# A change to a kernel

A Trainium2 kernel in Tile. Each change is traced through the code before it is run; then its result is given, and at the end why.

## The inputs

The reference program's inputs, by name, type and shape:

~~~text
L0_attn_u: float32 [4, 1024, 256]
L0_attn_in_proj_w: float32 [1288, 256]
L0_attn_conv_w: float32 [768, 1, 4]
L0_attn_conv_b: float32 [768]
L0_attn_dt_bias: float32 [8]
L0_attn_A_log: float32 [3, 8]
L0_attn_D: float32 [8]
L0_attn_norm_w: float32 [512]
L0_attn_out_proj_w: float32 [256, 512]
L0_ffn_gate_w: float32 [8, 256]
L0_ffn_gate_b: float32 [8]
L0_ffn_w1: float32 [8, 256, 352]
L0_ffn_b1: float32 [8, 352]
L0_ffn_w3: float32 [8, 256, 352]
L0_ffn_b3: float32 [8, 352]
L0_ffn_w2: float32 [8, 352, 256]
L0_ffn_b2: float32 [8, 256]
L0_ffn_sw1: float32 [256, 352]
L0_ffn_sb1: float32 [352]
L0_ffn_sw3: float32 [256, 352]
L0_ffn_sb3: float32 [352]
L0_ffn_sw2: float32 [352, 256]
L0_ffn_sb2: float32 [256]
~~~

## The kernel

This version passes the check below. Parts that the changes do not touch are left out, as marked.

~~~python
from contextlib import ExitStack
import concourse.bass as bass
import concourse.tile as tile
from concourse import mybir
from concourse.masks import make_identity
from concourse._compat import with_exitstack
F32 = mybir.dt.float32
I32 = mybir.dt.int32
ENG = mybir.EngineType
AF = mybir.ActivationFunctionType
ALU = mybir.AluOpType
AX = mybir.AxisListType
PSUM = bass.MemoryType.PSUM
P = 128
D = 256
KD = D // P
# ... lines 17 to 26 left out
E = 8
H = 352
HCH = [(0, 128), (128, 128), (256, 96)]
T = 512
NSUB = T // P
# ... lines 32 to 34 left out
CUTS = (5, 7)
DX = D + 4
# ... lines 37 to 49 left out
def kernel_body(
    ctx: ExitStack,
    tc: tile.TileContext,
    u: bass.AP,
    in_wT: bass.AP,
    out_wT: bass.AP,
    gate_wT: bass.AP,
    cols: bass.AP,
    rows: bass.AP,
    w1: bass.AP,
    w3: bass.AP,
    w2: bass.AP,
    sw1: bass.AP,
    sw3: bass.AP,
    sw2: bass.AP,
    b2: bass.AP,
    out: bass.AP,
):
# ... lines 68 to 70 left out
    NTILE = B * NHALF
    NCHUNK = NTILE * NSUB
    NTOK = NTILE * T
    ROWS = NTOK + P
    NB = 2 * NTOK // P + E - 1
    EARLY = 2 * CUTS[0] * T // P - (E - 1)
    NS = NSUB * N_HEADS
    def pool_in(stack, name, bufs, **kw):
        return stack.enter_context(tc.tile_pool(name=name, bufs=bufs, **kw))
    const = pool_in(ctx, "const", 1)
    k1 = pool_in(ctx, "k1", 1)
    k2 = pool_in(ctx, "k2", 2)
    k3 = pool_in(ctx, "k3", 3)
    k4 = pool_in(ctx, "k4", 4)
    k6 = pool_in(ctx, "k6", 6)
    k12 = pool_in(ctx, "k12", 12)
    ps_m = pool_in(ctx, "ps_m", 3, space=PSUM)
    ps_h = pool_in(ctx, "ps_h", 2, space=PSUM)
    ps_p = pool_in(ctx, "ps_p", 2, space=PSUM)
    ps_z = pool_in(ctx, "ps_z", 1, space=PSUM)
    front, rest = ctx.enter_context(ExitStack()), ctx.enter_context(ExitStack())
    fx = [
        pool_in(front, "fx0", 1),
        pool_in(rest, "fx1", 1, side="right"),
    ]
    f1 = pool_in(front, "f1", 1)
    f2 = pool_in(rest, "f2", 2, side="right")
    f3 = pool_in(rest, "f3", 3, side="right")
    def bc(ap, shape):
        return ap.to_broadcast(shape)
    ctx.enter_context(tc.manual_schedule())
    pieces = []
    SLOT = 16.4
    def put(place, f, *args):
        pieces.append((place, len(pieces), f, args))
    def tokens(x, at):
# ... lines 107 to 112 left out
    def load_u(at):
        u_sb = f1.tile([P, NSUB, D], F32, tag="u", name=f"u_{at}")
        nc.sync.dma_start(out=u_sb, in_=tokens(u, at))
        u_tiles[at] = u_sb
    u_tiles[0] = f1.tile([P, NSUB, D], F32, tag="u", name="u_0")
    for i in range(NSUB):
        (nc.sync, nc.scalar)[i // 2].dma_start(out=u_tiles[0][:, i], in_=chunk_of(u, i))
    win = const.tile([P, KD, D_PROJ], F32, name="win")
    rows_sb = const.tile([P, R_ALL], F32, name="rows_sb")
    cols_sb = const.tile([P, C_ALL], F32, name="cols_sb")
    wout = const.tile([P, NYC, D], F32, name="wout")
    in_w = in_wT.rearrange("(k p) d -> p k d", p=P)
    def load_win(engine, c0, c1):
        engine.dma_start(out=win[:, :, c0:c1], in_=in_w[:, :, c0:c1])
# ... lines 127 to 129 left out
    nc.sync.dma_start(out=rows_sb, in_=rows.partition_broadcast(P))
# ... lines 131 to 140 left out
    ident = const.tile([P, P], F32, name="ident")
    make_identity(nc, ident)
    ones = const.tile([P, P], F32, name="ones")
    nc.gpsimd.memset(ones, 1.0)
    def triangle(name, base, step, channel):
        t = const.tile([P, P], F32, name=name)
        nc.gpsimd.affine_select(
            out=t, in_=ones, compare_op=ALU.is_ge, fill=0.0, base=base,
            pattern=[[step, P]], channel_multiplier=channel,
# ... lines 150 to 155 left out
    ident4 = const.tile(SH, F32, name="ident4")
    nc.gpsimd.tensor_copy(ident4, bc(ident.unsqueeze(1), SH))
    mhalf = const.tile([P, 1], F32, name="mhalf")
    nc.gpsimd.memset(mhalf, -0.5)
    ea = const.tile([P, N_SCALES, N_HEADS], F32, name="ea")
# ... lines 161 to 163 left out
    a_neg = const.tile([P, N_HEADS], F32, name="a_neg")
# ... lines 165 to 168 left out
    for i in range(2):
        t = const.tile([NS, P], F32, name=f"daT{i}")
        nc.gpsimd.memset(t[:, 0:1], 0.0)
        daT.append(t)
    lt = triangle("lt", -1, 1, -1)
    rank = const.tile([P, E], F32, name="rank")
    for e in range(E):
        nc.gpsimd.memset(rank[:, e : e + 1], float(E - e))
    def counting(name, n):
        i = const.tile([P, n], I32, name=name + "_i")
        nc.gpsimd.iota(i, pattern=[[1, n]], base=0, channel_multiplier=0)
        f = const.tile([P, n], F32, name=name)
        nc.gpsimd.tensor_copy(f, i)
        return f
    block_no = counting("block_no", NB)
    eoff = const.tile([P, E], F32, name="eoff")
    nc.gpsimd.tensor_scalar(eoff, block_no[:, :E], float(ROWS), None, ALU.mult)
    HG = 2 * H + E
    sw13 = const.tile([P, KD, HG], F32, name="sw13")
    sw2_sb = const.tile([P, HCK, D], F32, name="sw2_sb")
    w13 = const.tile([P, E, KD, 2, H], F32, name="w13")
    w2_sb = [None, None, const.tile([P, E, D], F32, name="w2_2")]
    nc.gpsimd.memset(w2_sb[2][H - 2 * P :], 0.0)
    def load_b2():
        nc.sync.dma_start(
            out=w2_sb[2][H - 2 * P : H - 2 * P + 1], in_=b2[:E].unsqueeze(0)
        )
    def first_biases(at, e):
        with nc.allow_non_contiguous_dma(reason="704 biases of an expert"):
# ... lines 198 to 205 left out
    neg_d = tc.dram_tile((len(NEG), H), F32, name="neg_d")
    neg = const.tile([len(NEG), H], F32, name="neg")
    nc.gpsimd.memset(neg, 0.0)
    def load_rows_0():
        for w, many in enumerate((w1, w3)):
            nc.sync.dma_start(out=neg[w * E : (w + 1) * E], in_=many[:, 0])
        for i in range(2 * E, len(NEG)):
            nc.sync.dma_start(out=neg[i : i + 1, : NEG[i].shape[0]], in_=NEG[i].unsqueeze(0))
# ... lines 214 to 216 left out
    def less_row_0(x, i):
        n = NEG[i].shape[0]
        nc.gpsimd.dma_start(
            out=x,
            in_=neg_d[i, :n].partition_broadcast(P).unsqueeze(1).to_broadcast([P, KD, n]),
            accum_op=ALU.add,
        )
    def load_shared(place):
        def of(w, n):
            return sw13[:, :, w * H : w * H + n]
        def first():
            for w, src in enumerate((sw1, sw3, gate_wT)):
                nc.sync.dma_start(
                    out=of(w, src.shape[-1]), in_=src.rearrange("(k p) h -> p k h", p=P)
# ... lines 231 to 234 left out
                out=sw2_sb[:, 0:2], in_=sw2[0 : 2 * P].rearrange("(c p) d -> p c d", p=P)
            )
            nc.sync.dma_start(out=sw2_sb[: H - 2 * P, 2], in_=sw2[2 * P : H])
            nc.sync.dma_start(
                out=sw2_sb[H - 2 * P : H - 2 * P + 1, HCK - 1], in_=b2[E : E + 1]
            )
        put(place, first)
        for w in range(3):
            put(place + 9.0 + 2 * w, less_row_0, of(w, NEG[2 * E + w].shape[0]), 2 * E + w)
        put(place + 12.0, second)
        put(
            place + 24.0, first_biases,
            lambda w, h0, hn: sw13[0:1, 0, w * H + h0 : w * H + h0 + hn], E,
        )
    def load_first(e, w, place):
        def load():
            many = (w1, w3)[w]
            nc.sync.dma_start(
                out=w13[:, e, :, w], in_=many[e].rearrange("(k p) h -> p k h", p=P)
            )
            if w == 1:
                nc.sync.dma_start(out=w2_sb[2][: H - 2 * P, e], in_=w2[e][2 * P : H])
        put(place, load)
        put(place + 14.9, less_row_0, w13[:, e, :, w], w * E + e)
        if w == 1:
            put(
                place + 14.9 + SLOT, first_biases,
                lambda w, h0, hn: w13[0:1, e, 0, w, h0 : h0 + hn], e,
            )
    hid = []
    for i in range(3):
        t = const.tile([P, HX], F32, name=f"hid{i}")
# ... lines 267 to 294 stand in the diff
    def ok(k):
        return 0 <= k < NCHUNK
    tile_state = [{} for _ in range(NTILE)]
    chunk_state = [{} for _ in range(NCHUNK)]
    def by_head(t):
        return t.rearrange("p (c h) -> p c h", h=N_HEADS)
    def head_row(ap):
        return bc(ap.unsqueeze(1), [P, NSUB, N_HEADS])
    def bank(pool, tag, name):
        return pool.tile([P, T], F32, tag=tag, name=name)
    def turn_u(at, s, places=(0.0, 1.0, 1.6)):
        st = tile_state[at]
        pts = []
        def begin():
            st["uT"] = f2.tile([P, KD, T], F32, tag="uT", name=f"uT_{at}")
            u_sb = u_tiles.pop(at)
            for k in range(KD):
                pt = bank(ps_p, "pp", f"ptu_{at}_{k}")
                for i in range(NSUB):
                    nc.tensor.transpose(
                        pt[:, i * P : (i + 1) * P], u_sb[:, i, k * P : (k + 1) * P], ident
                    )
                pts.append(pt)
        def out_of(k):
            nc.scalar.copy(st["uT"][:, k], pts[k])
        put(s + places[0], begin)
        put(s + places[1], out_of, 0)
        put(s + places[2], out_of, 1)
    def steps(at, s, places=(0.0, 1.9, 3.2, 6.8, 10.8, 13.0), ps=(ps_p, "pp")):
        st = tile_state[at]
        def small(tag, n=NS):
            return k2.tile([P, n], F32, tag=tag, name=f"{tag}_{at}")
        def project():
            uT = st["uT"]
            pd = st["pd"] = bank(*ps, f"pd_{at}")
# ... lines 330 to 338 left out
        def begin():
            x = st["dt_x"] = small("dt_x")
            nc.vector.tensor_tensor(
                by_head(x), by_head(st["pd"][:, :NS]), head_row(rows_sb[:, R_DTB:R_ALOG]),
                ALU.add,
            )
            w = st["dt_w"] = small("dt_w")
            nc.vector.scalar_tensor_tensor(w, x, -1.0, x, ALU.mult, ALU.min)
        def exponential():
            nc.scalar.activation(st["dt_w"], st["dt_w"], AF.Exp)
        def series():
# ... lines 350 to 356 left out
            acc = small("dt_acc")
            nc.vector.tensor_scalar_mul(acc, q, SERIES[4])
            st.update(dt_s=s, dt_q=q, dt_acc=acc)
        def series_on():
            q, acc = st["dt_q"], st["dt_acc"]
            for x in SERIES[3:0:-1]:
                nc.vector.scalar_tensor_tensor(acc, acc, x, q, ALU.add, ALU.mult)
        def step():
            q, acc, s, x = st["dt_q"], st["dt_acc"], st["dt_s"], st["dt_x"]
            nc.vector.scalar_tensor_tensor(acc, acc, SERIES[0], q, ALU.add, ALU.mult)
            nc.vector.scalar_tensor_tensor(acc, acc, 1.0, s, ALU.add, ALU.mult)
            nc.vector.tensor_scalar_max(x, x, 0.0)
            dt = small("dt")
            nc.vector.scalar_tensor_tensor(dt, acc, 2.0, x, ALU.mult, ALU.add)
            a = small("a")
            nc.vector.tensor_tensor(by_head(a), by_head(dt), head_row(a_neg), ALU.mult)
            st.update(dt=dt, a=a)
        for place, f in zip(places, (project, begin, exponential, series, series_on, step)):
            put(s + place, f)
    def step_decays(at, s, places=(0.0, 3.3, 7.5), ps=(ps_p, "pp")):
        st = tile_state[at]
        def sums():
            a = st["a"]
            pc = st["pc"] = bank(*ps, f"pc_{at}")
# ... lines 381 to 392 left out
        for place, f in zip(places, (sums, exponentials, weights)):
            put(s + place, f)
    tail = k1.tile([P, NCC, D_CONV - 1], F32, name="tail")
    def carry(at):
# ... lines 397 to 400 left out
        for j in range(n):
            dst = corr if j == 0 else part
            nc.gpsimd.tensor_tensor(
                dst[:, :, : n - j], tail[:, :, j:], bc(w[:, :, j : j + 1], [P, NCC, n - j]),
                ALU.mult,
# ... lines 406 to 411 left out
    def channels(at, c, s, silu_at=None, ps=(ps_p, "pp")):
# ... lines 413 to 415 left out
        hold = {}
        def project():
            if c == 0:
                st["xbc"] = fx[at % 2].tile([P, NCC, T], F32, tag="xbc", name=f"xbc_{at}")
            pp = hold["pp"] = bank(*ps, f"pp_{at}_{c}")
# ... lines 421 to 434 left out
        def before(j):
            o = D_CONV - 1 - j
            cv = st["xbc"][:, c]
            nc.vector.scalar_tensor_tensor(
                cv[:, o:], hold["pp"][:, : T - o], cols_sb[:, cw + j : cw + j + 1], cv[:, o:],
                ALU.mult, ALU.add,
# ... lines 441 to 460 left out
    def at_of(k):
        at, i = divmod(k, NSUB)
        return tile_state[at], slice(i * P, (i + 1) * P), i * N_HEADS
    def per_head(t, h0):
        return bc(t[:, h0 : h0 + N_HEADS].unsqueeze(2), HP)
    stats = {}
    def stat_of(k):
        if k not in stats:
            stats[k] = k6.tile([P, 3], F32, tag="stat", name=f"stat_{k}")
        return stats[k]
    hstate = {}
    PER = NHALF * NSUB
# ... lines 473 to 489 left out
    def decays(k):
        ch = chunk_state[k]
        at, i = divmod(k, NSUB)
        def load(j):
# ... lines 494 to 499 left out
        def scan(j):
            el = ch[f"el{j}"] = k4.tile([P, HH * P], F32, tag="el", name=f"el_{k}_{j}")
            nc.vector.tensor_tensor_scan(
                el, ch[f"da{j}"], ident4.rearrange("p h t -> p (h t)"), 0.0, ALU.mult, ALU.add
            )
        return {
            "da0": lambda: load(0), "da1": lambda: load(1),
            "scan0": lambda: scan(0), "scan1": lambda: scan(1),
        }
    def turn_x(k):
# ... lines 510 to 514 left out
        def turn():
# ... lines 516 to 518 left out
            pb = ch["pb"] = bank(ps_m, "ps", f"pb_{k}")
            nc.tensor.transpose(pb[:, :P], bT, ident)
            nc.tensor.matmul(pb[:, P : 2 * P], bT, ch["cT"], start=True, stop=True)
            px = ch["px"] = bank(ps_m, "ps", f"px_{k}")
# ... lines 523 to 529 left out
        def xdt():
            nc.vector.tensor_tensor(
                heads(new("xdt")), heads(ch["px"]), per_head(st["dt"], h0), ALU.mult
            )
        def product(j):
            m = ch[f"el{j}"].rearrange("p (h t) -> p h t", h=HH)
            nc.vector.tensor_tensor(
                m, m, bc(ch["pb"][:, P : 2 * P].unsqueeze(1), SH), ALU.mult
            )
        def skip():
            nc.gpsimd.tensor_tensor(
                heads(new("y", k3)), heads(ch["x"]),
                bc(rows_sb[:, R_D:R_GB].unsqueeze(2), HP), ALU.mult,
            )
        def xw():
            nc.gpsimd.tensor_tensor(
                heads(new("xw")), heads(ch["x"]), per_head(st["dts"], h0), ALU.mult
# ... lines 547 to 551 left out
    def within(k):
        ch = chunk_state[k]
        def sums():
            py = ch["py"] = bank(ps_m, "ps", f"py_{k}")
            for h in range(N_HEADS):
                hd = slice(h * HEADDIM, (h + 1) * HEADDIM)
                m = ch[f"el{h // HH}"][:, h % HH * P : (h % HH + 1) * P]
                nc.tensor.matmul(py[:, hd], m, ch["xdt"][:, hd], start=True, stop=True)
        def add():
            nc.vector.tensor_add(ch["y"], ch["y"], ch["py"])
        return {"py": sums, "y_py": add}
    def across(k):
        ch = chunk_state[k]
        st, tok, h0 = at_of(k)
        first, last = k % PER == 0, k % PER == PER - 1
        def fade():
            h_new = ch["h"] = k2.tile([P, D_INNER], F32, tag="h", name=f"h_{k}")
            nc.gpsimd.tensor_tensor(
                heads(h_new), heads(hstate["h"]), per_head(st["dec"], 2 * NS + h0), ALU.mult
            )
        def before():
            pi = ch["pi"] = bank(ps_m, "ps", f"pi_{k}")
            nc.tensor.matmul(pi, ch["cT"], hstate["h"], start=True, stop=True)
        def scale():
            yi = ch["yi"] = k1.tile([P, D_INNER], F32, tag="yi", name=f"yi_{k}")
            for h in range(N_HEADS):
                hd = slice(h * HEADDIM, (h + 1) * HEADDIM)
# ... lines 579 to 582 left out
        def add():
            nc.gpsimd.tensor_add(ch["y"], ch["y"], ch["yi"])
        def state():
            pst = ch["pst"] = bank(ps_m, "ps", f"pst_{k}")
            nc.tensor.matmul(pst, ch["b"], ch["xw"], start=True, stop=True)
        def on():
            if not first:
# ... lines 590 to 602 left out
        if not first:
            d.update(pi=before, yi=scale, y_yi=add)
        if not last:
            d.update(pst=state, h=on)
        if not first and not last:
            d["fade"] = fade
        return d
    def mix_out(k):
        ch = chunk_state[k]
        def turn():
            pt = ch["pt"] = bank(ps_m, "ps", f"pt_{k}")
# ... lines 614 to 620 left out
        def project():
            po = ch["pmo"] = bank(ps_m, "ps", f"pmo_{k}")
            for c in range(NYC):
                nc.tensor.matmul(
                    po[:, :D], ch["yT"][:, c * P : (c + 1) * P], wout[:, c],
                    start=(c == 0), stop=(c == NYC - 1),
                )
        def load():
            x1 = ch["x1"] = k12.tile([P, DX], F32, tag="x1", name=f"x1_{k}")
            nc.sync.dma_start(out=x1[:, :D], in_=chunk_of(u, k))
        def add():
            x1 = ch["x1"][:, :D]
            nc.vector.scalar_tensor_tensor(
                x1, ch["pmo"][:, :D], stat_of(k)[:, 0:1], x1, ALU.mult, ALU.add
            )
            moments(stat_of(k + 1)[:, 1:3], x1, f"a_{k}")
        return {"pt": turn, "yT": yT, "pmo": project, "load_x1": load, "x1": add}
    def deviations(k):
        def roots():
# ... lines 640 to 645 left out
            nc.gpsimd.tensor_scalar(shift, st[:, 1:2], st[:, 2:3], -1.0, ALU.mult, ALU.mult)
        def scale():
            x1 = chunk_state[k - 1]["x1"][:, :D]
# ... lines 649 to 651 left out
        return {"roots": roots, "norm": scale} if ok(k - 1) else {"roots": roots}
    def turn_x1(k):
        ch = chunk_state[k]
        def turn():
            pt = ch["ptx"] = bank(ps_m, "ps", f"ptx_{k}")
# ... lines 657 to 660 left out
        def copy():
            x1T = ch["x1T"] = k3.tile([P, KD, P], F32, tag="x1T", name=f"x1T_{k}")
            nc.scalar.copy(x1T.rearrange("p k t -> p (k t)"), ch["ptx"][:, :D])
# ... lines 664 to 667 left out
    def block(name, hold, weights, ps=(ps_m, "ps"), logits=None):
        def first(w):
# ... lines 670 to 688 left out
        def turn():
            pt = hold["pt"] = bank(ps_m, "ps", f"pt_{name}")
# ... lines 691 to 695 left out
            hold["hT"] = k2.tile([P, HX], F32, tag="hT", name=f"hT_{name}")
            nc.scalar.copy(hold["hT"], hold["pt"][:, :HX])
        def second():
            po = hold["po"] = bank(*ps, f"po_{name}")
            for c in range(HCK):
                nc.tensor.matmul(
                    po[:, :D], hold["hT"][:, c * P : (c + 1) * P], weights(None, c),
                    start=(c == 0), stop=(c == HCK - 1),
                )
        return {
            "ph0": lambda: first(0), "ph1": lambda: first(1), "h1": h1, "hid": product,
            "silu": silu, "pt_h": turn, "hT": hT, "po": second,
        }
    def shared(k):
        ch = chunk_state[k]
        at, i = divmod(k, NSUB)
        def weights(w, c):
            if w is None:
                return sw2_sb[:, c]
            return sw13[:, c, :H] if w == 0 else sw13[:, c, H:]
        def logits(ph):
            st = tile_state[at]
            if i == 0:
                st["logit"] = k2.tile([P, NSUB, E], F32, tag="logit", name=f"logit_{at}")
            nc.vector.tensor_copy(st["logit"][:, i], ph[:, H : H + E])
        hold = {}
        d = block(f"s_{k}", hold, weights, logits=logits)
        first = d["ph0"]
        def ph0():
            hold["xT"] = ch["x1T"]
            first()
# ... lines 727 to 735 stand in the diff
    goes_on = const.tile([P, E, NSUB + 1], F32, name="goes_on")
    nc.gpsimd.memset(goes_on, 1.0)
    nc.gpsimd.memset(goes_on[:, :, 0], 0.0)
    counts = {}
    def route(at, s, gap=None):
        SE = [P, NSUB, E]
        sub = slice(at * NSUB, (at + 1) * NSUB)
        r = {}
        def t(tag, shape=SE):
            r[tag] = k1.tile(shape, F32, tag=f"r_{tag}", name=f"r_{tag}_{at}")
            return r[tag]
        def greatest(x):
            m = t("m", [P, NSUB])
            nc.vector.tensor_reduce(m, x, AX.X, ALU.max)
            return bc(m.unsqueeze(2), SE)
        def begin():
            logit = tile_state[at]["logit"]
            nc.vector.tensor_tensor(t("score"), logit, greatest(logit), ALU.subtract)
        def exponential():
            nc.scalar.activation(r["score"], r["score"], AF.Exp)
        def first_of_greatest(x, only):
            sel = t("sel")
            nc.vector.tensor_tensor(sel, x, greatest(x), ALU.is_equal)
            nc.vector.tensor_tensor(sel, sel, bc(rank.unsqueeze(1), SE), ALU.mult)
            nc.vector.tensor_tensor(only, sel, greatest(sel), ALU.is_equal)
        def choose():
            score = r["score"]
            sm = t("sum", [P, NSUB])
            nc.vector.tensor_reduce(sm, score, AX.X, ALU.add)
            nc.vector.reciprocal(sm, sm)
            nc.vector.tensor_tensor(vals[:, :, 1], score, bc(sm.unsqueeze(2), SE), ALU.mult)
            left = t("left")
            nc.vector.tensor_tensor(
                left, vals[:, :, 1], bc(rows_sb[:, R_GB:R_ALL].unsqueeze(1), SE), ALU.add
# ... lines 770 to 772 left out
        def choose_second():
            oh, left = r["oh"], r["left"]
            nc.vector.scalar_tensor_tensor(
                left, oh[:, :, 0], -3.0e38, left, ALU.mult, ALU.add
            )
            first_of_greatest(left, oh[:, :, 1])
        def count():
# ... lines 780 to 787 left out
                nc.vector.tensor_copy(both[:, :, 0], counts["run"][:, :, NSUB])
            run = counts["run"] = r["run"] = k2.tile(
                [P, E, NSUB + 1], F32, tag="r_run", name=f"r_run_{at}"
            )
            nc.vector.tensor_tensor_scan(
                run.rearrange("p e i -> p (e i)"), goes_on.rearrange("p e i -> p (e i)"),
                both.rearrange("p e i -> p (e i)"), 0.0, ALU.mult, ALU.add,
            )
            if at + 1 in (*CUTS, NTILE):
                counts[at + 1] = run[:, :, NSUB]
        def rows():
            pr = r["pr"] = bank(ps_m, "ps", f"pr_{at}")
            out = pr[:, : NSUB * E].rearrange("p (e i) -> p e i", i=NSUB)
            nc.tensor.matmul(out, lt, r["both"][:, :, 1:], start=True, stop=False)
            nc.tensor.matmul(out, ones, r["run"][:, :, :NSUB], start=False, stop=True)
        def pick():
            nc.vector.tensor_tensor(
                vals[:, :, 0], r["pr"][:, : NSUB * E].rearrange("p (e i) -> p i e", i=NSUB),
                bc(eoff.unsqueeze(1), SE), ALU.add,
            )
            S = [P, NSUB, 2, 3, E]
            pk = t("pick", S)
            nc.vector.tensor_tensor(
                pk, bc(r["oh"].unsqueeze(3), S), bc(vals.unsqueeze(2), S), ALU.mult
            )
            two = t("two", S[:-1])
            nc.vector.tensor_reduce(two, pk, AX.X, ALU.add)
            idx = k2.tile([P, NSUB, 2], I32, tag="r_idx", name=f"r_idx_{at}")
            nc.vector.tensor_copy(idx, two[:, :, :, 0])
            tile_state[at]["idx"] = idx.rearrange("p i j -> p (i j)")
        def information():
            two = r["two"]
            info = k2.tile([P, NSUB, DX - D], F32, tag="r_info", name=f"r_info_{at}")
            nc.gpsimd.tensor_sub(info[:, :, 0], two[:, :, 0, 1], two[:, :, 1, 1])
            nc.gpsimd.tensor_copy(info[:, :, 1], two[:, :, 1, 1])
            nc.gpsimd.tensor_copy(info[:, :, 2], two[:, :, 0, 2])
            nc.gpsimd.tensor_copy(info[:, :, 3], token_no[:, sub])
            tile_state[at]["info"] = info
        if gap is None:
            row = s + SLOT
            soon = at + 1 >= CUTS[0]
            where = (
                s - 1.4, s + 1.2, *((s + 7.3, s + 11.7, s + 16.9) if soon else (s + 3.9, s + 6.7, s + 14.9)),
                row + (7.1 if soon else 3.7), row + (7.4 if soon else 4.0), row + 12.3,
# ... lines 832 to 835 left out
        for place, f in zip(
            where,
            (begin, exponential, choose, choose_second, count, rows, pick, information),
        ):
            put(place, f)
    def apart(ins, own, *others):
        for group in others:
            tc.declare_no_dep(ins, group=group, reason="rows of their own")
        tc.add_to_no_dep_group(own, ins)
    def early_tile(at):
        return at < CUTS[0]
    def scatter(k):
        at, i = divmod(k, NSUB)
        idx, x1 = tile_state[at]["idx"], chunk_state[k]["x1"]
        nc.gpsimd.tensor_copy(x1[:, D:], tile_state[at]["info"][:, i])
        for j in range(2 * i, 2 * i + 2):
            s = nc.gpsimd.indirect_dma_start(
                out=xs,
                out_offset=bass.IndirectOffsetOnAxis(ap=idx[:, j : j + 1], axis=0),
                in_=x1, in_offset=None,
                bounds_check=E * ROWS - 1, oob_is_err=False,
            )
            if early_tile(at):
                apart(s.ins, "rows", "rows")
            else:
                apart(s.ins, "late rows", "rows", "late rows", "early blocks")
    SKIP = "worked out on the chip from counts, in range by construction"
    def number(ap, engine, most):
# ... lines 864 to 867 left out
    late = {}
    tabs = {}
    def t_of(tag, shape, dtype=F32):
        tabs[tag] = k1.tile(shape, dtype, tag=f"t_{tag}", name=f"t_{tag}")
        return tabs[tag]
    def count_of(c):
        NJ = c * NSUB
        def rows():
            pn = bank(ps_m, "ps", f"pn_{c}")
            nc.tensor.matmul(pn[:, :E], ones, counts[c], start=True, stop=True)
            nc.vector.tensor_copy(t_of(f"n{c}", [P, E]), pn[:, :E])
        def blocks(which):
            n = tabs[f"n{c}"]
            big = k1.tile([P, E, NCHUNK], F32, tag="t_big", name=f"t_{which}{c}")[:, :, :NJ]
# ... lines 882 to 884 left out
            nc.vector.tensor_tensor(
                big, bc(n.unsqueeze(2), [P, E, NJ]), bc(no.unsqueeze(1), [P, E, NJ]), op
            )
            nc.vector.tensor_reduce(t_of(f"{which}{c}", [P, E]), big, AX.X, ALU.add)
        return rows, blocks
    def running(out, x, n):
        nc.vector.tensor_tensor_scan(out, ones[:, :n], x, 0.0, ALU.mult, ALU.add)
    row_no = const.tile([P, NCHUNK + 1], F32, name="row_no")
    nc.gpsimd.tensor_scalar(row_no, block_no[:, : NCHUNK + 1], float(P), None, ALU.mult)
    def places(tag, b0, b1, end, step, ex_step, n):
        m = b1 - b0
        SM = [P, m, n]
        past, what = (
            k1.tile([P, 10 * 4 * E], F32, tag=f"t_{of}", name=f"t_{of}_{tag}")[:, : m * n]
            .rearrange("p (a b) -> p a b", b=n)
            for of in ("past", "what")
        )
        row, ex = tabs["row"][:, b0:b1], tabs["ex"][:, b0:b1]
        def which():
            nc.vector.tensor_tensor(
                past, bc(block_no[:, b0:b1].unsqueeze(2), SM), bc(end.unsqueeze(1), SM),
                ALU.is_ge,
            )
            nc.vector.tensor_tensor(what, past, bc(step.unsqueeze(1), SM), ALU.mult)
        def rows():
            nc.vector.tensor_reduce(row, what, AX.X, ALU.add)
            nc.vector.scalar_tensor_tensor(
                row, block_no[:, b0:b1], float(P), row, ALU.mult, ALU.add
            )
            if ex_step is not None:
                nc.vector.tensor_tensor(past, past, bc(ex_step.unsqueeze(1), SM), ALU.mult)
        def experts():
            nc.vector.tensor_reduce(ex, past, AX.X, ALU.add)
            nc.vector.tensor_copy(tabs["row_i"][:, b0:b1], row)
            nc.vector.tensor_copy(tabs["ex_i"][:, b0:b1], ex)
            nc.vector.tensor_scalar(ex, ex, -1.0, float(E), ALU.mult, ALU.add)
        return which, rows, experts
    def first_table(s, gap):
        c = CUTS[0]
        rows, blocks = count_of(c)
        for tag in ("row", "ex"):
            t_of(tag, [P, NB])
            t_of(tag + "_i", [P, NB], I32)
        end, step = t_of("end_1", [P, E]), t_of("step_1", [P, E])
        def ends():
            full = tabs[f"full{c}"]
            running(end, full, E)
            nc.vector.tensor_scalar(step, full, -float(P), float(ROWS), ALU.mult, ALU.add)
        put(s, rows)
        put(s + gap, blocks, "full")
        put(s + gap, ends)
        for i, f in zip((2, 3, 3), places("1", 0, EARLY, end, step, None, E)):
            put(s + i * gap, f)
        put(s + 4 * gap, blocks, "need")
    def last_table(s, gap):
# ... lines 940 to 943 left out
        a = CUTS[0]
        three = [count_of(c) for c in (CUTS[1], NTILE)]
        upto = (f"full{a}", f"need{a}", f"need{CUTS[1]}", f"need{NTILE}")
        def lengths():
            nc.vector.memset(begun[:, 0], 0.0)
            for i in range(3):
                nc.vector.tensor_copy(begun[:, i + 1], tabs[upto[i]])
            nc.vector.tensor_copy(length[:, 0], tabs[upto[0]])
            for i in range(1, 4):
                nc.vector.tensor_sub(length[:, i], tabs[upto[i]], tabs[upto[i - 1]])
        def ends():
            n = 4 * E
            running(end, length.rearrange("p a b -> p (a b)"), n)
            base = t_of("base", [P, n + 1])
            nc.vector.tensor_sub(
                base[:, :n], begun.rearrange("p a b -> p (a b)"), end
            )
            nc.vector.tensor_add(
                base[:, :n], base[:, :n], length.rearrange("p a b -> p (a b)")
            )
            nc.vector.scalar_tensor_tensor(
                base[:, :n].rearrange("p (a b) -> p a b", b=E),
                base[:, :n].rearrange("p (a b) -> p a b", b=E), float(P),
                bc(eoff.unsqueeze(1), [P, 4, E]), ALU.mult, ALU.add,
            )
            nc.vector.tensor_scalar(
                base[:, n:], end[:, n - 1 :], -float(P), float(E * ROWS), ALU.mult, ALU.add
            )
            nc.vector.tensor_sub(step, base[:, 1:], base[:, :n])
        def bounds():
            nc.vector.tensor_add(t_of("last", [P, E]), tabs[f"n{NTILE}"], eoff)
# ... lines 975 to 982 stand in the diff
            nc.gpsimd.memset(ex_step[:, 3, E - 1 :], 0.0)
        put(s - 4 * gap, expert_steps)
        (rows_b, blocks_b), (rows_c, blocks_c) = three
        put(s - 3 * gap, rows_b)
        put(s - 2 * gap, blocks_b, "need")
        put(s, rows_c)
        put(s + 0.5, bounds)
        put(s + gap, blocks_c, "need")
        put(s + 2 * gap, lengths)
        put(s + 3 * gap, ends)
        for e in range(E):
            put(s + (1 + e // 2) * gap + 0.5, fill_up, e)
        for i, b0 in enumerate(range(EARLY, NB, 10)):
            for f in places(
                f"2_{b0}", b0, min(b0 + 10, NB), end, step,
                ex_step.rearrange("p a b -> p (a b)"), 4 * E,
            ):
                put(s + (4 + i) * gap, f)
    def open_experts():
        front.close()
        late["w2"] = pool_in(ctx, "bw", 1)
        for c in range(2):
            w2_sb[c] = late["w2"].tile([P, E, D], F32, name=f"w2_{c}")
            for e0 in range(0, E, 4):
                nc.scalar.dma_start(
                    out=w2_sb[c][:, e0 : e0 + 4],
                    in_=w2[e0 : e0 + 4, c * P : (c + 1) * P].rearrange("e p d -> p e d"),
# ... lines 1010 to 1016 stand in the diff
        def load():
            xg = hold["xg"] = k12.tile([P, DX], F32, tag="x1", name=f"xg_{n}")
            at = number(tabs["row_i"][0:1, b : b + 1], ENG.SP, E * ROWS + (E - 2) * P)
            ins = nc.sync.dma_start(out=xg, in_=xs[bass.ds(at, P), :]).ins
            if b < EARLY:
                apart(ins, "early blocks", "late rows")
        def which():
            e = number(tabs["ex_i"][0:1, b : b + 1], ENG.PE, E - 1)
            hold["one"] = bass.ds(e, 1)
        def turn():
            pt = hold["px"] = bank(ps_p, "pp", f"px_{n}")
            for k in range(KD):
                nc.tensor.transpose(
                    pt[:, k * P : (k + 1) * P], hold["xg"][:, k * P : (k + 1) * P], ident
                )
        def xT():
            xT = hold["xT"] = k3.tile([P, KD, P], F32, tag="x1T", name=f"xgT_{n}")
            nc.vector.tensor_copy(xT.rearrange("p k t -> p (k t)"), hold["px"][:, :D])
# ... lines 1035 to 1048 stand in the diff
            return ap.rearrange("p e h -> p (e h)")
        def yb():
            hold["yb"] = k4.tile([P, D], F32, tag="yb", name=f"yb_{n}")
            nc.scalar.activation(
                hold["yb"], hold["po"][:, :D], AF.Copy, scale=hold["wt"]
# ... lines 1054 to 1066 stand in the diff
        }
    def finish(k):
        n = f"{k}"
        hold = {}
        last = k >= CUTS[1] * NSUB
        def of(x):
# ... lines 1073 to 1081 stand in the diff
                moments(mv[:, c], hold[0][:, c], f"b_{n}_{c}")
        def root():
            rsqrt(hold["mv"][:, :, 1])
            if last:
                mv = hold["mv"]
                shift = hold["shift"] = late["b"].tile([P, 1], F32, tag="sh", name=f"sh_{n}")
                nc.gpsimd.tensor_scalar(
                    shift, mv[:, 1, 0:1], mv[:, 1, 1:2], -1.0, ALU.mult, ALU.mult
                )
        def norm():
            x, mv = hold[0], hold["mv"]
            for c in range(2):
                if last and c == 1:
                    nc.scalar.activation(
                        x[:, c], x[:, c], AF.Identity, bias=hold["shift"], scale=mv[:, c, 1:2]
                    )
                else:
                    nc.vector.tensor_scalar(
                        x[:, c], x[:, c], mv[:, c, 0:1], mv[:, c, 1:2], ALU.subtract, ALU.mult
                    )
            b, r = divmod(k, NHALF * NSUB)
# ... lines 1103 to 1109 stand in the diff
        "pi": (0, 3.75), "yi": (0, 4.7), "y_yi": (0, 6.5),
        "pst": (0, 4.6), "h": (0, 5.5), "fade": (-1, 7.8), "sq": (0, 8.0), "y_sz": (0, 8.7),
        "da0": (-2, 9.0), "da1": (-2, 5.0), "scan0": (-1, 2.7), "scan1": (-2, 13.7),
        "px": (-1, 7.9), "b": (-1, 8.8), "x": (-1, 9.0), "el0": (-1, 8.8), "xdt": (-1, 9.4),
        "el1": (-1, 10.0), "skip": (-1, 10.2), "xw": (-1, 11.2),
        "ph0": (2, 5.5), "ph1": (2, 6.7), "h1": (2, 7.6), "hid": (2, 8.0), "silu": (2, 9.7),
        "pt": (0, 11.7), "yT": (0, 12.5), "pz": (-1, 12.1), "sz": (-1, 14.6),
        "pt_h": (2, 13.9), "hT": (2, 14.3), "pmo": (0, 14.2), "po": (2, 15.9),
        "roots": (0, 8.9), "norm": (0, 13.2),
    }
    BLOCK = {
        "load": -9.0, "which": -2.0, "px": -2.2, "xT": -1.1, "weight": -0.6, "ph0": 0.0,
# ... lines 1122 to 1128 stand in the diff
    line = [END + GAP * n for n in range(NB)]
    of_shared = {NCHUNK - 2: line.pop(2), NCHUNK - 1: line.pop(4)}
    begins += line
    FIRST = {
        "da0": -11.45, "da1": -11.4, "pz": -6.5, "sz": -3.2, "scan0": -4.0, "scan1": -2.6,
        "px": -3.5, "b": -2.6, "x": -2.4, "el0": -2.5, "xdt": -2.4, "el1": -1.4, "skip": -0.8,
        "xw": 0.5,
    }
    SHARED = {
        "ptx": -1.5, "x1T": -1.2, "one": -0.9, "ph0": 0.0, "h1": 1.3, "ph1": 1.5, "hid": 2.8,
        "silu": 3.4, "pt_h": 5.4, "hT": 5.8, "po": 7.1, "acc": 8.5,
    }
    for k in range(NCHUNK + 1):
        ps = deviations(k)
        if ok(k):
            for f in (gate, decays, turn_x, within, across, mix_out, turn_x1, shared):
                ps.update(f(k))
        for name, f in ps.items():
            slot, place = CHUNK[name]
            place += (k + slot) * SLOT
            if k == 0 and name in FIRST:
                place = FIRST[name]
            if k in of_shared and name in SHARED:
                place = of_shared[k] + SHARED[name]
            elif k == NCHUNK:
                place = of_shared[k - 1] + {"roots": -6.0, "norm": -4.0}[name]
            put(place, f)
    H2 = (ps_h, "ph")
    turn_u(0, -25.0)
    channels(0, 0, -20.9, -11.0)
    steps(0, -19.2, (0.0, 1.9, 2.4, 2.7, 2.7, 2.7), H2)
    for c, s in zip(range(1, NCC), (-17.4, -15.7, -14.0, -10.0, -8.3)):
        channels(0, c, s, max(s + 5.0, -10.9), H2 if c in (2, 4) else (ps_p, "pp"))
    step_decays(0, -12.4, (0.0, 0.9, 6.0), H2)
    put(-20.0, load_u, 1)
    turn_u(1, -5.5)
    put(-19.9, load_wout)
    put(-8.9, scale_wout)
    put(-3.0, load_b2)
    put(-19.8, load_rows_0)
# ... lines 1169 to 1176 stand in the diff
        at, i = divmod(k, NSUB)
        s = k * SLOT
        if i < 3:
            for j in range(2):
                if at + 1 < NTILE:
                    channels(at + 1, 2 * i + j, s + (2.0 if k else -1.9, 8.7)[j])
        elif at + 2 < NTILE:
            turn_u(at + 2, s + 2.0)
            steps(at + 2, s + 4.65)
        if i == 1 and at + 2 < NTILE:
            put(s, load_u, at + 2)
        if k % NSUB == 0 and at + 1 < NTILE:
            step_decays(at + 1, s + 10.35 + (SLOT if at == 0 else 0.0))
        if i < 3 and k >= 3 and n_first < 2 * E:
            load_first(n_first // 2, n_first % 2, s)
            n_first += 1
    for at in range(1, NTILE, NHALF):
        put((at - 1) * NSUB * SLOT - 0.5, carry, at)
    for at in range(NTILE):
        soon = at + 1 >= CUTS[0]
        k = NSUB * at + (6 if soon else 7)
        if at < NTILE - 1:
            route(at, k * SLOT - (5.0 if soon else 0.0))
            for c in range(NSUB):
                put(
                    (k + 1) * SLOT + ((12.4, 14.8, 19.1, 21.4)[c] if soon else 13.6 + SLOT * c),
                    scatter,
                    at * NSUB + c,
                )
    after = of_shared[NCHUNK - 1] + GAP + 0.2
    route(NTILE - 1, after, GAP)
    for c in range(NSUB):
        put(after + (6 + c) * GAP + 2.0, scatter, NCHUNK - NSUB + c)
    first_table((NSUB * CUTS[0] + 3) * SLOT + 9.7, SLOT)
    last_table(after + 4 * GAP, GAP)
    put((NCHUNK - NSUB - 1) * SLOT + 14.0, open_experts)
    put(END, open_finish)
    for b in range(NB):
        for name, f in chosen(b).items():
# ... lines 1216 to 1233 stand in the diff
def kernel(**inputs):
    import numpy as np
    import concourse.bacc as bacc
    from concourse.bass_utils import run_bass_kernel_spmd as run
    a = {k: np.asarray(v) for k, v in inputs.items()}
    m = {k[len("L0_attn_"):]: v for k, v in a.items() if k.startswith("L0_attn_")}
    f = {k[len("L0_ffn_"):]: v for k, v in a.items() if k.startswith("L0_ffn_")}
    def hidden_cols(many, one):
        v = np.concatenate([many, one[None]], 0)
        v = np.pad(v, ((0, 0), (0, len(HCH) * P - H)))
        return v.reshape(E + 1, len(HCH), P).transpose(2, 0, 1).reshape(P, -1)
    def chunk_cols(v):
        return v.reshape(-1, P, v.shape[-1]).transpose(1, 0, 2).reshape(P, -1)
    cols = np.concatenate(
        [
            hidden_cols(f["b1"], f["sb1"]),
            hidden_cols(f["b3"], f["sb3"]),
            chunk_cols(m["conv_w"].reshape(CONV_DIM, D_CONV)),
            chunk_cols(m["conv_b"][:, None]),
            chunk_cols(m["norm_w"][:, None]),
        ],
        1,
    )
    rows = np.concatenate([m["dt_bias"], m["A_log"].reshape(-1), m["D"], f["gate_b"]])
    ins = {
        "u": m["u"],
        "in_wT": m["in_proj_w"].T,
        "out_wT": m["out_proj_w"].T,
        "gate_wT": f["gate_w"].T,
        "cols": cols,
        "rows": rows,
# ... lines 1265 to 1274 left out
    for name, v in ins.items():
        v = np.ascontiguousarray(v)
        arrays[f"in_{name}_dram"] = v
        args.append(
            nc.dram_tensor(
# ... lines 1280 to 1282 left out
    args.append(nc.dram_tensor("out_dram", m["u"].shape, F32, kind="ExternalOutput").ap())
# ... lines 1284 to 1286 left out
    return r.results[0]["out_dram"]
~~~

## The check

Each version is built for the chip and then run in the instruction-level simulator with its race detector on. The run must end, and the outputs must be finite and agree with the reference within bounds. A version can fail by a data race, a semaphore race, a deadlock, NaN or inf, wrong values, a read of memory that it has not written, or a refusal by the build. The simulator fills memory that was never written with NaN and refuses most reads of bytes that still belong to an earlier tile. Tile gives a tile its slot at its first write; tiles of one tag take their slots in the order in which the code first writes them, while other ready work may be reordered; a deadlock over slots is found when the kernel is built. The race detector takes semaphore waits and drains, with what follows from them, as order. Queue order serves between TensorE's matmuls and transposes, except in the row-tile case below; on another engine it does not order a compute instruction's write after an earlier compute instruction's read, whatever the distance. It also counts as data races, when nothing orders them, two engines on one PSUM bank and 32-partition quadrant, reads included; two matmuls from different row tiles of one tiling mode into one bank and quadrant; and two Pool instructions in which different Q7 cores both read or both write the same 16 partitions, the cores being counted from each operand's start partition. A wait on an engine's compute instruction covers its earlier compute instructions. Most reads of SBUF or PSUM bytes last written under another tensor's name are refused, padding included.

## Change 1, to the kernel above

~~~diff
--- before.py
+++ after.py
@@ -267,28 +267,23 @@
         nc.gpsimd.memset(t[:, H:], 0.0)
         nc.gpsimd.memset(t[:, H : H + 1], 1.0)
         hid.append(t)
-    pad = const.tile([P, DX], F32, name="pad")
+    NPAD = 2 * E - 1
+    pad = const.tile([P, DX - 1], F32, name="pad")
     nc.gpsimd.memset(pad, 0.0)
-    numbers = const.tile([P, NCHUNK + 1], I32, name="numbers")
-    nc.gpsimd.iota(numbers, pattern=[[P, NCHUNK + 1]], base=0, channel_multiplier=1)
-    token_no = const.tile([P, NCHUNK], F32, name="token_no")
-    nc.gpsimd.tensor_copy(token_no, numbers[:, :NCHUNK])
-    nc.gpsimd.tensor_copy(pad[:, DX - 1 :], numbers[:, NCHUNK:])
+    numbers = const.tile([P, NCHUNK + NPAD], I32, name="numbers")
+    nc.gpsimd.iota(numbers, pattern=[[P, NCHUNK + NPAD]], base=NTOK, channel_multiplier=1)
+    token_no = const.tile([P, NCHUNK + NPAD], F32, name="token_no")
+    nc.gpsimd.tensor_copy(token_no, numbers)
+    pad_no = token_no[:, NCHUNK:]
     xs = tc.dram_tile((E * ROWS + (E - 1) * P, DX), F32, name="xs")
-    accd = [tc.dram_tile((NTOK + P, D), F32, name=f"acc{j}") for j in range(2)]
+    accd = tc.dram_tile((NTOK, D), F32, name="acc")
+    yd = tc.dram_tile((2 * NTOK + NPAD * P, D), F32, name="yd")
     dad = [tc.dram_tile((NS, P), F32, name=f"dad{t}") for t in range(NTILE)]
     def clear_rest():
-        nc.sync.dma_start(
-            out=xs[E * ROWS :].rearrange("(j p) d -> p j d", p=P),
-            in_=bc(pad.unsqueeze(1), [P, E - 1, DX]),
-        )
-        nc.sync.dma_start(out=accd[0][NTOK:], in_=pad[:, :D])
-    def clear_sum(j):
-        n = (NTOK // P + 1) // 3
-        nc.sync.dma_start(
-            out=accd[1][j * n * P : (j + 1) * n * P].rearrange("(j p) d -> p j d", p=P),
-            in_=bc(pad[:, :D].unsqueeze(1), [P, n, D]),
-        )
+        rest = xs[E * ROWS :].rearrange("(j p) d -> p j d", p=P)
+        nc.sync.dma_start(out=rest[:, :, : DX - 1], in_=bc(pad.unsqueeze(1), [P, E - 1, DX - 1]))
+        with nc.allow_non_contiguous_dma(reason="a number a row"):
+            nc.sync.dma_start(out=rest[:, :, DX - 1], in_=pad_no[:, E:])
     def rsqrt(x):
         nc.gpsimd.tensor_scalar(x, x, EPS, None, ALU.add)
         nc.gpsimd.tensor_tensor(x, x, bc(mhalf, list(x.shape)), ALU.pow)
@@ -727,9 +722,7 @@
         def acc():
             t = k4.tile([P, D], F32, tag="yb", name=f"acc_{k}")
             nc.vector.tensor_add(t, ch["x1"][:, :D], hold["po"][:, :D])
-            ins = nc.sync.dma_start(out=accd[0][k * P : (k + 1) * P], in_=t).ins
-            if not early_tile(at):
-                apart(ins, "late tokens", "early sums")
+            nc.sync.dma_start(out=accd[k * P : (k + 1) * P], in_=t)
         return {**d, "ph0": ph0, "acc": acc}
     vals = const.tile([P, NSUB, 3, E], F32, name="vals")
     nc.gpsimd.tensor_copy(vals[:, :, 2], bc(rank.unsqueeze(1), [P, NSUB, E]))
@@ -975,8 +968,13 @@
             nc.vector.tensor_copy(t_of("last_i", [P, E], I32), tabs["last"])
         def fill_up(e):
             at = number(tabs["last_i"][0:1, e : e + 1], ENG.SP, E * ROWS - P)
-            ins = nc.sync.dma_start(out=xs[bass.ds(at, P), :], in_=pad).ins
-            apart(ins, "late rows", "rows", "late rows", "early blocks")
+            with nc.allow_non_contiguous_dma(reason="a number a row"):
+                two = [
+                    nc.sync.dma_start(out=xs[bass.ds(at, P), c], in_=x).ins
+                    for c, x in ((slice(0, DX - 1), pad), (slice(DX - 1, DX), pad_no[:, e : e + 1]))
+                ]
+            for ins in reversed(two):
+                apart(ins, "late rows", "rows", "late rows", "early blocks")
         def expert_steps():
             nc.gpsimd.memset(ex_step, 1.0)
             nc.gpsimd.memset(ex_step[:, :3, E - 1], 1.0 - E)
@@ -1010,7 +1008,7 @@
                 )
     def open_finish():
         rest.close()
-        late["b"] = pool_in(ctx, "b6", 6, side="right")
+        late["b"] = pool_in(ctx, "b4", 4, side="right")
     def chosen(b):
         n = f"c_{b}"
         hold = {}
@@ -1035,14 +1033,18 @@
             nc.vector.memset(xT[0:1, 0], 1.0)
         def weight():
             xg = hold["xg"]
+            first = k6.tile([P, 1], F32, tag="first", name=f"first_{n}")
+            nc.vector.tensor_tensor(
+                first, xg[:, D + 2 : D + 3], tabs["ex"][:, b : b + 1], ALU.is_equal
+            )
             to = hold["to"] = k6.tile([P, 1], I32, tag="to", name=f"to_{n}")
-            nc.vector.tensor_copy(to, xg[:, DX - 1 :])
+            nc.vector.scalar_tensor_tensor(
+                to, first, -float(NTOK), xg[:, DX - 1 :], ALU.mult, ALU.add
+            )
             wt = hold["wt"] = k6.tile([P, 1], F32, tag="wt", name=f"wt_{n}")
-            nc.vector.tensor_scalar(
-                wt, xg[:, D + 2 : D + 3], tabs["ex"][:, b : b + 1], xg[:, D : D + 1],
-                ALU.is_equal, ALU.mult,
-            )
-            nc.vector.tensor_add(wt, wt, xg[:, D + 1 : D + 2])
+            nc.vector.scalar_tensor_tensor(
+                wt, first, xg[:, D : D + 1], xg[:, D + 1 : D + 2], ALU.mult, ALU.add
+            )
         def weights(w, k):
             one = hold["one"]
             ap = w2_sb[k][:, one] if w is None else w13[:, one, k, w]
@@ -1054,13 +1056,12 @@
             )
         def add():
             s = nc.gpsimd.indirect_dma_start(
-                out=accd[b % 2],
+                out=yd,
                 out_offset=bass.IndirectOffsetOnAxis(ap=hold["to"], axis=0),
                 in_=hold["yb"], in_offset=None,
-                bounds_check=NTOK + P - 1, oob_is_err=True, compute_op=ALU.add,
-            )
-            if b < EARLY:
-                apart(s.ins, "early sums", "late tokens")
+                bounds_check=2 * NTOK + NPAD * P - 1, oob_is_err=False,
+            )
+            apart(s.ins, "results", "results", "complete tokens")
         return {
             **block(n, hold, weights, (ps_p, "pp")), "load": load, "which": which, "px": turn, "xT": xT,
             "weight": weight, "yb": yb, "add": add,
@@ -1073,9 +1074,13 @@
             return x[k * P : (k + 2) * P].rearrange("(c p) d -> p c d", p=P)
         def load(j):
             x = hold[j] = late["b"].tile([P, 2, D], F32, tag=f"fin{j}", name=f"fin_{n}_{j}")
-            nc.sync.dma_start(out=x, in_=of(accd[j]))
-        def add():
-            nc.vector.tensor_add(hold[0], hold[0], hold[1])
+            if j == 0:
+                nc.sync.dma_start(out=x, in_=of(accd))
+            else:
+                ins = nc.sync.dma_start(out=x, in_=of(yd[(j - 1) * NTOK : j * NTOK])).ins
+                tc.add_to_no_dep_group("complete tokens", ins)
+        def add(j):
+            nc.vector.tensor_add(hold[0], hold[0], hold[j])
         def mean():
             mv = hold["mv"] = late["b"].tile([P, 2, 2], F32, tag="mv", name=f"mv_{n}")
             for c in range(2):
@@ -1103,7 +1108,7 @@
             nc.sync.dma_start(
                 out=out[b, r * P : (r + 2) * P].rearrange("(c p) d -> p c d", p=P), in_=x
             )
-        return {"load": load, "add": add, "mean": mean, "root": root, "norm": norm}
+        return {"load": load, "add1": lambda: add(1), "add2": lambda: add(2), "mean": mean, "root": root, "norm": norm}
     CHUNK = {
         "load_x1": (0, 0.0), "x1": (1, 0.2), "acc": (3, 1.3), "y_py": (0, 2.0),
         "py": (0, 0.0), "ptx": (2, 1.8), "x1T": (2, 2.1), "one": (2, 2.5),
@@ -1122,7 +1127,7 @@
         "h1": 1.3, "ph1": 1.5, "hid": 2.8, "silu": 3.4, "pt_h": 5.4, "hT": 5.8, "po": 7.1,
         "yb": 8.5, "add": 9.0,
     }
-    FINISH = {"add": 4.4, "mean": 4.6, "root": 6.2, "norm": 8.8}
+    FINISH = {"add1": 0.4, "add2": 0.8, "mean": 1.2, "root": 2.8, "norm": 5.4}
     GAP = 4.2
     END = NCHUNK * SLOT
     begins = [k * SLOT + 1.8 for k in range(NCHUNK - NSUB, NCHUNK)]
@@ -1169,8 +1174,6 @@
     put(-8.8, negative)
     put(-2.9, clear_rest)
     load_shared(2.0)
-    for j in range(3):
-        put((2 + j) * SLOT, clear_sum, j)
     steps(1, -0.3, (0.0, 8.0, 9.0, 15.5, 18.5, 21.5))
     n_first = 0
     for k in range(NCHUNK):
@@ -1216,18 +1219,18 @@
             put(begins[b] + BLOCK[name], f)
     def finish_at(k, b, then=0.0):
         ps = finish(k)
-        for n in (b, b + 1):
-            put(begins[n] + 14.0, ps["load"], n % 2)
+        put(begins[b] + 7.0, ps["load"], 0)
+        for j in (1, 2):
+            put(begins[b] + 9.5, ps["load"], j)
         for name, place in FINISH.items():
-            put(begins[b + 1] + 14.0 + then + place, ps[name])
-    begins.append(begins[-1] + GAP)
+            put(begins[b] + 14.0 + then + place, ps[name])
     ready = [2 * T * c // P + E - 2 for c in CUTS]
     for i in range(10):
         finish_at(2 * i, ready[0] + int(1.6 * i))
     for i in range(4):
         finish_at(NSUB * CUTS[0] + 2 * i, ready[1] + int(1.5 * i))
     for i in range(2):
-        finish_at(NSUB * CUTS[1] + 2 * i, NB - 2, 2.0 * i)
+        finish_at(NSUB * CUTS[1] + 2 * i, NB - 1, 2.0 * i)
     pieces.sort(key=lambda p: p[:2])
     for _, _, f, args in pieces:
         f(*args)
~~~

### Trace

1. Hunks in order.
- Hunk 1: `pad` shrinks to [128, 259]. `numbers` and `token_no` become NCHUNK + NPAD columns wide (NPAD = 15), with iota base NTOK. `accd` becomes one DRAM tile, `yd` is new, `clear_rest` splits into two DMAs, `clear_sum` goes.
- Hunk 2: the `acc` store goes to the single `accd` and loses `apart`.
- Hunk 3: `fill_up` becomes two DMAs into `xs`.
- Hunk 4: `late["b"]` gets 4 slots instead of 6.
- Hunk 5: `weight` gains the k6 tag `first`; `to` (I32) and `wt` come from `scalar_tensor_tensor`.
- Hunk 6: `add` becomes a plain scatter into `yd`, in group "results".
- Hunk 7: `finish` loads three tiles (tag `fin2` is new); the `yd` loads join "complete tokens"; two adds.
- Hunks 8 to 11: FINISH places, removal of the `clear_sum` calls, load places, last block NB - 1.

2. Constants. The finish loops cover k = 0..18, 20..26, 28, 30, two chunks each, so NCHUNK = 32, NTILE = 8, NTOK = 4096. ROWS = 4224, NB = 64 + 7 = 71, EARLY = 40 - 7 = 33, `ready` = [46, 62]. `yd` has 8192 + 1920 = 10112 rows.

3. Row numbers. `numbers[p, c]` = 4096 + 128c + p. Tokens (c = 0..31) carry 4096 + token. `pad_no[:, j]` = 8192 + 128j + p, at most 10111, inside `bounds_check`. `fill_up(e)` uses columns 0..7 and `clear_rest` columns 8..14, seven for seven blocks. In `weight`, `first` is 1 where `xg[:, D + 2]` equals `tabs["ex"]`, which holds E - ex, the rank. Then `to` = token for a first choice and 4096 + token for a second. Padding has rank 0 in column D + 2 and `ex` lies in 1..8, so `to` stays at 8192 or above. All values are exact in fp32. `wt` = first·info0 + info1 is the old expression. Every real row of `yd` has exactly one writer, so the arithmetic holds.

4. `clear_rest`. The two DMAs write disjoint columns, 0..258 and 259. The second has 128 × 7 single-element descriptors, 56 per engine, far below 65,535. `pad` and `token_no` are fully written on GpSimd beforehand, and no edge is declared away. This closes.

5. `fill_up`. Both DMAs are traced before either `apart`. The sixteen DMAs write rows n..n + 127 of each expert's region, at most row 4223 of 4224, apart from the scattered rows. Late block loads are not declared apart from "late rows", so they wait for both halves. This closes too.

6. Order of `yd` writes and reads. `apart(s.ins, "results", "results", "complete tokens")` drops, for a scatter, the edges to earlier scatters and to earlier finish loads. The finish load only calls `tc.add_to_no_dep_group`, so it keeps its edges to the scatters traced before it. The passing code lists its own group among `others` in `apart(s.ins, "rows", "rows")`, which shows that membership alone drops nothing. The question is whether all writers of a load's rows are traced before that load.
- `add` of block b sits at `begins[b] + 9.0` and the `yd` loads at `begins[b] + 9.5`, so blocks 0..b precede them.
- Phase 1, tiles 0..4: 5120 rows. The blocks "full5" and "need5" sum to at most 40 + 7 = 47, last index 46 = `ready[0]`, which is i = 0's block.
- Phase 2, tiles 0..6: 7168 rows, at most 56 + 7 = 63 blocks, last index 62 = `ready[1]`.
- Phase 3: b = 70, the last block.
- `begins` rises monotonically: 461.0, 477.4, 493.8, 510.2, then END = 524.8 onward in steps of 4.2.
No load is traced ahead of a writer of its rows.

7. Does a load wait for every earlier scatter or only for the newest? The Trainium skill, DMA: Bandwidth & Descriptors, states that nothing orders DMAs across engines and that only the full completion count means landed data. So each scatter's completion must follow from a wait. The declaration is made per instruction against a group, and the load makes none. The same structure carries the `xs` block loads behind mutually unordered "rows" scatters, where one load depends on the scatters of twenty chunks. Two scatters in flight on one DMA semaphore can fill each other's count, but Tile places those waits itself and the kernel adds no manual increment.

8. Later scatters against earlier loads, now unordered. Take the load of k = 0 (rows 0..255 and 4096..4351) against blocks 47..70. A partial block at the end of "need5" also holds later tokens' rows, and those go to their own `yd` rows. Blocks after 46 begin at block need5 of their expert, so they hold only tokens of tiles 5..7 or padding. Likewise blocks after 62 hold only tile 7 or padding. The written rows and the read rows are disjoint.

9. Scatter against scatter on padding rows. An expert's padding block n..n + 127 is read once, and only up to the end of its last block. Spare blocks: `base[:, n:]` maps block total + j to row E·ROWS + 128j, j ≤ 6, each with its own `pad_no` column 8 + j. No two scatters share a destination, and indices within one DMA are unique, as that page's rule for indirect scatters demands. An expert whose last block was read in an earlier phase still reads after `fill_up`, since every b ≥ EARLY load keeps its edge to "late rows".

10. Unwritten memory. `yd` is never cleared, but the plain scatter does not read it. Rows 0..8191 are each written before their load (step 6), and padding rows are never loaded. `accd` rows come from `acc`, the last at `of_shared[31] + 8.5` = 545.8 + 8.5. The first finish load is at `begins[46] + 7.0`, well past 700. The removed `clear_sum` only served accumulation, and nothing else waited on it.

11. Slots. Finishes start at blocks 46, 47, 49, 50, 52, at least 4.2 apart. `fin0` lives from +7.0 to +19.4, so 12.4 long. Starts at 0, 4.2, 12.6 and 16.8 give at most three live. `fin1` lives from +9.5 to +14.4. At the end, finishes fall on blocks 65, 66, 70, 70: the store of 66 is at 19.4, the loads of 70 at 16.8 + 7 = 23.8, so two to three are live. Four slots suffice for these tiles, for `mv` and for `sh`.

12. Space. Before: 2 tags × 6 × 2048 = 24576 bytes per partition. After: 3 × 4 × 2048 = 24576. The new `first` tag and the wider `numbers` and `token_no` add a few hundred bytes, partly offset by fewer `mv` and `sh` slots. The total cannot be formed from the printed lines.

13. Operands. Both `scalar_tensor_tensor` calls run on VectorE with SBUF operands from partition 0. The Trainium skill, VectorE: DVE Perf Modes, requires equal start partitions, which holds. The I32 output from fp32 compute is a 4-byte SBUF write of an exact integer. `bc(pad.unsqueeze(1), ...)` repeats only the source.

14. Weighing. No fault that is certain on every schedule was found. The riskiest new access is the `yd` load among unordered scatters. It is closed by the place `begins[b] + 9.5` following `add` at 9.0, and by `ready` bounding the last block of each token. The remaining risks are a race report on `yd`, then a space refusal with a tight SBUF. The forecast is a pass.

Verdict before the run: it passes the check (chance of passing: 70 in 100).

### Result

The version passed the check.

## Why change 1 passed

A near version failed with a data race:

~~~text
RaceCondition: Single-core race (core 0)
WRITE(yd_191) without proper synchronization with prior op WRITE(yd_191) that updates DMASW2_49 to 304, but this WRITE only waited on DMASW2_49 >= 288. Both are SDMA packets (numbered per (queue, engine) ring, over the whole run, in the order their producers registered them): prior is packet #146 on SWDGE queue 0 (qPoolDynamic) engine 6; current is packet #147 on SWDGE queue 0 (qPoolDynamic) engine 2: different SDMA engines of one queue, and nothing but a waited semaphore orders packets across engines. Remedy: wait the earlier DMA's semaphore before issuing the later one, or keep every packet  [cut]
[cut]
~~~

From that version to this one:

~~~diff
--- before.py
+++ after.py
@@ -268,20 +268,21 @@
         nc.gpsimd.memset(t[:, H : H + 1], 1.0)
         hid.append(t)
-    pad = const.tile([P, DX], F32, name="pad")
+    NPAD = 2 * E - 1
+    pad = const.tile([P, DX - 1], F32, name="pad")
     nc.gpsimd.memset(pad, 0.0)
-    numbers = const.tile([P, NCHUNK + 1], I32, name="numbers")
-    nc.gpsimd.iota(numbers, pattern=[[P, NCHUNK + 1]], base=NTOK, channel_multiplier=1)
-    token_no = const.tile([P, NCHUNK], F32, name="token_no")
-    nc.gpsimd.tensor_copy(token_no, numbers[:, :NCHUNK])
-    nc.gpsimd.tensor_copy(pad[:, DX - 1 :], numbers[:, NCHUNK:])
+    numbers = const.tile([P, NCHUNK + NPAD], I32, name="numbers")
+    nc.gpsimd.iota(numbers, pattern=[[P, NCHUNK + NPAD]], base=NTOK, channel_multiplier=1)
+    token_no = const.tile([P, NCHUNK + NPAD], F32, name="token_no")
+    nc.gpsimd.tensor_copy(token_no, numbers)
+    pad_no = token_no[:, NCHUNK:]
     xs = tc.dram_tile((E * ROWS + (E - 1) * P, DX), F32, name="xs")
     accd = tc.dram_tile((NTOK, D), F32, name="acc")
-    yd = tc.dram_tile((2 * NTOK + P, D), F32, name="yd")
+    yd = tc.dram_tile((2 * NTOK + NPAD * P, D), F32, name="yd")
     dad = [tc.dram_tile((NS, P), F32, name=f"dad{t}") for t in range(NTILE)]
     def clear_rest():
-        nc.sync.dma_start(
-            out=xs[E * ROWS :].rearrange("(j p) d -> p j d", p=P),
-            in_=bc(pad.unsqueeze(1), [P, E - 1, DX]),
-        )
+        rest = xs[E * ROWS :].rearrange("(j p) d -> p j d", p=P)
+        nc.sync.dma_start(out=rest[:, :, : DX - 1], in_=bc(pad.unsqueeze(1), [P, E - 1, DX - 1]))
+        with nc.allow_non_contiguous_dma(reason="a number a row"):
+            nc.sync.dma_start(out=rest[:, :, DX - 1], in_=pad_no[:, E:])
     def rsqrt(x):
         nc.gpsimd.tensor_scalar(x, x, EPS, None, ALU.add)
@@ -968,6 +969,11 @@
         def fill_up(e):
             at = number(tabs["last_i"][0:1, e : e + 1], ENG.SP, E * ROWS - P)
-            ins = nc.sync.dma_start(out=xs[bass.ds(at, P), :], in_=pad).ins
-            apart(ins, "late rows", "rows", "late rows", "early blocks")
+            with nc.allow_non_contiguous_dma(reason="a number a row"):
+                two = [
+                    nc.sync.dma_start(out=xs[bass.ds(at, P), c], in_=x).ins
+                    for c, x in ((slice(0, DX - 1), pad), (slice(DX - 1, DX), pad_no[:, e : e + 1]))
+                ]
+            for ins in reversed(two):
+                apart(ins, "late rows", "rows", "late rows", "early blocks")
         def expert_steps():
             nc.gpsimd.memset(ex_step, 1.0)
@@ -1054,5 +1060,5 @@
                 out_offset=bass.IndirectOffsetOnAxis(ap=hold["to"], axis=0),
                 in_=hold["yb"], in_offset=None,
-                bounds_check=2 * NTOK + P - 1, oob_is_err=False,
+                bounds_check=2 * NTOK + NPAD * P - 1, oob_is_err=False,
             )
             apart(s.ins, "results", "results", "complete tokens")
~~~

The riskiest place is the scatter in `add`. `apart(s.ins, "results", "results", "complete tokens")` removes the order between scatters into `yd`, so no two may share a destination row. The rule is in the message: only a waited semaphore orders packets across SDMA engines. The Trainium skill, DMA: Bandwidth & Descriptors, says the same.

Real rows are unique: `to` is the token for a first choice, 4096 + token for a second. Padding rows are the weak point. In the near version `pad[:, DX - 1 :]` carried one column, 8192 + p, for every padded block, so different blocks scattered onto the same rows 8192..8319. That fits the message: two writes of `yd_191` on SWDGE queue 0, engines 6 and 2, with a wait of 288 against an update to 304. The scatter in `add` is the only writer of `yd`, so both writes come from it.

This version gives each padded region its own column: `pad_no[:, e : e + 1]` in `fill_up`, `pad_no[:, E:]` in `clear_rest`. Rows are 8192 + 128j + p for j = 0..14, at most 10111, inside `yd` and `bounds_check`.

The original kernel also shared one pad number, but its scatters into `accd[b % 2]` were declared apart only from "late tokens" and stayed ordered among themselves within each of the two tensors. A chip run: not run.

The trace in hindsight. Steps 3 and 9 decided it: each padded region has its own `pad_no` column, so unordered scatters share no row. Step 14 named the `yd` load as riskiest; the near version broke at scatter against scatter.

Step 6 is false in "onward in steps of 4.2": `line.pop(2)` and `line.pop(4)` leave two gaps of 8.4 (524.8, 529.0, 537.4, 541.6, 550.0). The sequence still rises.

Steps 6 and 7 inferred from the passing code that group membership drops no edge and that a load waits on every earlier scatter. The counts for "full" and "need" rested on left-out lines of `blocks`. The result settles both doubts of step 14: no race report on `yd`, no space refusal.

To carry over. When indirect scatters into one DRAM tensor are declared independent of each other, list every destination row across all of them, including the rows that padding entries are sent to, and check that none is shared.
